# A change to a kernel

A Trainium2 kernel in raw Bass. Each change is traced through the code before it is run; then its result is given, and at the end why.

## The inputs

From the reference program:

~~~python
kernel_name = 'mk_xattn_seq_d4_seqx_r4_80d237'
~~~

The reference program's inputs, by name, type and shape:

~~~text
x: float32 [4, 512, 512]
ctx_2048: float32 [4, 512, 512]
mask_Bx1xSxS2_ff0: float32 [4, 1, 512, 512]
mask_1x1xSxS2_fc1: float32 [1, 1, 512, 512]
mask_Bx1xSxS2_ff1: float32 [4, 1, 512, 512]
L0_xattn_Wq: float32 [512, 512]
L0_xattn_bq: float32 [512]
L0_xattn_Wk: float32 [512, 128]
L0_xattn_bk: float32 [128]
L0_xattn_Wv: float32 [512, 128]
L0_xattn_bv: float32 [128]
L0_xattn_Wo: float32 [512, 512]
L0_xattn_bo: float32 [512]
L0_xattn_gamma: float32 [512]
L0_xattn_beta: float32 [512]
L1_xattn_ln1_s: float32 [512]
L1_xattn_ln1_b: float32 [512]
L1_xattn_w_qkv: float32 [512, 1536]
L1_xattn_b_qkv: float32 [1536]
L1_xattn_w_ao: float32 [512, 512]
L1_xattn_b_ao: float32 [512]
L1_xattn_ln2_s: float32 [512]
L1_xattn_ln2_b: float32 [512]
L1_xattn_w_q: float32 [512, 512]
L1_xattn_b_q: float32 [512]
L1_xattn_w_kv: float32 [512, 1024]
L1_xattn_b_kv: float32 [1024]
L1_xattn_w_co: float32 [512, 512]
L1_xattn_b_co: float32 [512]
L1_xattn_ln3_s: float32 [512]
L1_xattn_ln3_b: float32 [512]
L1_xattn_w1: float32 [512, 2048]
L1_xattn_b1: float32 [2048]
L1_xattn_w2: float32 [2048, 512]
L1_xattn_b2: float32 [512]
L2_xattn_ln1_w: float32 [512]
L2_xattn_ln1_b: float32 [512]
L2_xattn_ln2_w: float32 [512]
L2_xattn_ln2_b: float32 [512]
L2_xattn_maa_x: float32 [512]
L2_xattn_maa_w1: float32 [512, 160]
L2_xattn_maa_w2: float32 [5, 32, 512]
L2_xattn_maa_stack: float32 [1, 5, 512]
L2_xattn_time_decay: float32 [512]
L2_xattn_td_w1: float32 [512, 64]
L2_xattn_td_w2: float32 [64, 512]
L2_xattn_u: float32 [32, 16, 1]
L2_xattn_Wr: float32 [512, 512]
L2_xattn_Wk: float32 [512, 512]
L2_xattn_Wv: float32 [512, 512]
L2_xattn_Wg: float32 [512, 512]
L2_xattn_Wo: float32 [512, 512]
L2_xattn_gn_w: float32 [512]
L2_xattn_gn_b: float32 [512]
L2_xattn_ffn_maa_k: float32 [512]
L2_xattn_ffn_maa_r: float32 [512]
L2_xattn_Wfk: float32 [512, 512]
L2_xattn_Wfr: float32 [512, 512]
L2_xattn_Wfv: float32 [512, 512]
L3_xattn_ln1_w: float32 [512]
L3_xattn_ln1_b: float32 [512]
L3_xattn_ln2_w: float32 [512]
L3_xattn_ln2_b: float32 [512]
L3_xattn_maa_x: float32 [512]
L3_xattn_maa_w1: float32 [512, 160]
L3_xattn_maa_w2: float32 [5, 32, 512]
L3_xattn_maa_stack: float32 [5, 512]
L3_xattn_time_decay: float32 [512]
L3_xattn_decay_w1: float32 [512, 64]
L3_xattn_decay_w2: float32 [64, 512]
L3_xattn_faaaa: float32 [32, 16]
L3_xattn_Wr: float32 [512, 512]
L3_xattn_Wk: float32 [512, 512]
L3_xattn_Wv: float32 [512, 512]
L3_xattn_Wg: float32 [512, 512]
L3_xattn_Wo: float32 [512, 512]
L3_xattn_gn_w: float32 [512]
L3_xattn_gn_b: float32 [512]
L3_xattn_ffn_maa_k: float32 [512]
L3_xattn_ffn_maa_r: float32 [512]
L3_xattn_ffn_Wk: float32 [512, 512]
L3_xattn_ffn_Wr: float32 [512, 512]
L3_xattn_ffn_Wv: float32 [512, 512]
~~~

## The kernel

This version passes the check below. Parts that the changes do not touch are left out, as marked.

~~~python
from contextlib import ExitStack
import concourse.bass as bass
from concourse import mybir
F32 = mybir.dt.float32
F32R = mybir.dt.float32r
ALU = mybir.AluOpType
ACT = mybir.ActivationFunctionType
AX = mybir.AxisListType
P = 128
B, L, H = 4, 512, 512
C = H // P
FFN = 4
WSLOTS = 3
# ... lines 14 to 17 left out
PSLOTS = LAG + 1
VECTORS = ['bq0', 'bk0', 'ln1_s', 'ln1_b', 'bq1', 'bk1', 'ln2_s', 'ln2_b', 'bq2', 'bk2', 'ln3_s', 'ln3_b',
           'b1_0', 'b1_1', 'b1_2', 'b1_3']
RWKV_VECTORS = ['ln1_w', 'ln1_b', 'ln2_w', 'ln2_b', 'maa_x', 'maa_k', 'maa_w', 'maa_v', 'maa_r', 'maa_g',
                'decay', 'u', 'gn_w', 'gn_b', 'ffn_k', 'ffn_r']
for _layer in (2, 3):
    VECTORS += [f'{n}_{_layer}' for n in RWKV_VECTORS]
COL = {n: C * k for k, n in enumerate(VECTORS)}
ROWS = {0: ['bv', 'bo', 'gamma', 'beta'], 1: ['bv', 'b_ao', 'bv2', 'b_co', 'b2']}
NROWS = 4
# ... lines 28 to 34 stand in the diff
class Signal:
    def __init__(self, sem, known):
        self.sem, self.count, self.known, self.marks = sem, 0, known, {}
    def reach(self, *label):
        self.count += 1
        assert label not in self.marks, label
        self.marks[label] = self.count
        return self.sem, 1
    def when(self, *label):
        return self.sem, (self.known[label] if self.known is not None else 1)
class Ring:
    def __init__(self, known):
        self.labels, self.known = [], known
    def take(self, *label):
        self.labels.append(label)
        n = len(self.labels) - 1
        return RING0 + n % RING, self.labels[n - RING] if n >= RING else None
    def bank(self, *label):
        return RING0 + (self.known[label] if self.known is not None else 0) % RING
# ... lines 54 to 60 stand in the diff
    def place(name, shape, offset, dt=F32):
        n = 1
        for s in shape[1:]:
            n *= s
        assert base + offset + 4 * n <= top, (name, offset + 4 * n)
        return nc.alloc_sbuf_tensor_at(name, shape, dt, offset=base + offset), offset + -(-4 * n // 32) * 32
    at = 0
    x, at = place('x', [P, C, H], at)
    ctxT, at = place('ctxT', [P, C, L], at)
    wring, at = place('wring', [P, WSLOTS, C * H], at)
    maskA, at = place('maskA', [P, C, L], at)
    maskB, at = place('maskB', [P, C, L], at)
    neg, at = place('neg', [P, C, L], at)
    khi0, _ = place('khi0', [P, L], at - 4 * C * L, F32R)
    klo0, _ = place('klo0', [P, L], at - 4 * (C - 1) * L, F32R)
    cols, at = place('cols', [P, C * len(VECTORS)], at)
    scaled, at = place('scaled', [P, 3 * C], at)
    ident, at = place('ident', [P, P], at)
    ones_block, at = place('ones_block', [P, P], at)
    permute, at = place('permute', [P, P], at)
    permute_back, at = place('permute_back', [P, P], at)
    gather, at = place('gather', [P, 4, 32], at)
    stats, at = place('stats', [P, C, 6], at)
    moments, at = place('moments', [P, C, 2], at)
    rstd, at = place('rstd', [P, C], at)
    varep, at = place('varep', [P, C], at)
    minus_half, at = place('minus_half', [P, 32], at)
    top_common = at
    rows, at = place('rows', [P, NROWS, H], at)
    srcT, at = place('srcT', [P, C, L], at)
    v1, at = place('v1', [P, C, H], at)
    v0, _ = place('v0', [P, C, 8, 32], at - 8192)
    oT, at = place('oT', [P, C, L], at)
    probs, at = place('probs', [P, PSLOTS, C, L], at)
    xn, _ = place('xn', [P, C, H], at - 4 * PSLOTS * C * L)
    pT, at = place('pT', [P, 4, C, L], at)
    hidden, _ = place('hidden', [P, 2, C, L], at - 4 * 4 * C * L)
    qstack, at = place('qstack', [96, 2, 4, L], at, F32R)
    kstack, at = place('kstack', [96, 2, 4, L], at, F32R)
    split, at = place('split', [P, 2, L], at)
    hi, at = place('hi', [P, 4, L], at, F32R)
    lo, at = place('lo', [P, 4, L], at, F32R)
    row_max, at = place('row_max', [P, PSLOTS, C], at)
    row_sum, at = place('row_sum', [P, PSLOTS, C], at)
    row_inv, at = place('row_inv', [P, PSLOTS, C], at)
    at = top_common
    xa, at = place('xa', [P, C, L + 1], at)
    sx, at = place('sx', [P, C, L], at)
    mix, at = place('mix', [P, 4, C, L], at)
    xn2, _ = place('xn2', [P, C, H], at - 16 * C * L)
    centred, _ = place('centred', [P, C, H], at - 16 * C * L)
    squared, _ = place('squared', [P, C, H], at - 12 * C * L)
    gated, _ = place('gated', [P, C, L], at - 8 * C * L)
    decay, at = place('decay', [P, C, L], at)
    z, at = place('z', [P, 2, L], at)
    tdh, at = place('tdh', [64, L], at)
    kT, at = place('kT', [P, 2, L], at)
    rT, at = place('rT', [P, 2, L], at)
    vT, at = place('vT', [P, 2, L], at)
    vhi, at = place('vhi', [P, 2, L], at, F32R)
    vlo, at = place('vlo', [P, 2, L], at, F32R)
    ruk, at = place('ruk', [P, 2, L], at)
    bonus, at = place('bonus', [P, 2, L], at)
    kvp, at = place('kvp', [P, 3, L], at)
    state, at = place('state', [P, 3, L + 1], at)
    prod, at = place('prod', [P, 3, L], at)
# ... lines 127 to 132 stand in the diff
    ginv, at = place('ginv', [P, C, 32], at)
    with ExitStack() as stack:
        ps = stack.enter_context(nc.psum_tensor('ps', [P, 8, 512], F32))
        sems = {n: stack.enter_context(nc.semaphore(n)) for n in SIGNALS + LOADS + [f'w{i}' for i in range(WSLOTS)]}
        setup_in = stack.enter_context(nc.semaphore('setup_in'))
        sig = {n: Signal(sems[n], (known or {}).get(n)) for n in SIGNALS}
        ring = Ring((known or {}).get('ring'))
        S = sig
        tile_ready, act_emptied, dve_emptied = S['tile_ready'], S['act_emptied'], S['dve_emptied']
        act_done, dve_done, pool_done = S['act_done'], S['dve_done'], S['pool_done']
        def col(name, c):
            return cols[:, COL[name] + c:COL[name] + c + 1]
        with nc.Block() as block:
            @block.sync
            def _(sp):
# ... lines 148 to 154 left out
        with nc.Block() as block:
            @block.gpsimd
            def _(pool):
                pool.memset(minus_half[:, :], -0.5)
            @block.vector
            def _(dve):
# ... lines 161 to 167 left out
        def take(pe, *label):
            bank, before = ring.take(*label)
            if before is not None:
                evac_wait(pe, before)
            return ps[:, bank, :]
        uses = {b: n for n, b in enumerate(BLOCKS)}
        def weights(name):
            return wring[:, uses[name] % WSLOTS, :]
        def w_wait(pe, name):
            n = uses[name]
            pe.wait_ge(sems[f'w{n % WSLOTS}'], 16 * (n // WSLOTS + 1))
        loaded = [0]
        def load_weights(sp, upto, freed):
            while loaded[0] <= uses[upto]:
                n = loaded[0]
                if n >= WSLOTS:
                    sp.wait_ge(*freed(BLOCKS[n - WSLOTS]))
                sp.dma_start(wring[:, n % WSLOTS, :], a['blocks'][n]).then_inc(sems[f'w{n % WSLOTS}'], 16)
                loaded[0] += 1
        LAST = {'kv0': ('v', 0, 3), 'q0': ('q', 0, 3), 'o0': ('out', 0, 3),
                'v1': ('v', 1, 3), 'q1': ('q', 1, 3), 'k1': ('k', 1, 3), 'o1': ('out', 1, 3),
                'v2': ('v', 2, 3), 'q2': ('q', 2, 3), 'k2': ('k', 2, 3), 'o2': ('out', 2, 3)}
# ... lines 190 to 196 stand in the diff
            if name.startswith('down'):
                return S['mlp_ready'].when(name)
            return tile_ready.when(*LAST[name])
        def to_T(pe, tile, w, src, oc, base_=0, fin=None, fcs=range(C), ready=None):
            for fc in fcs:
                if ready is not None:
                    ready(fc)
                m = nc.tensor.matmul(tile, w[:, base_ + fc * H + oc * P:base_ + fc * H + (oc + 1) * P],
                                     src[:, fc, :], start=(fc == 0), stop=(fc == C - 1))
            if C - 1 in fcs:
                m.then_inc(*fin)
        def to_N(pe, tile, w, src, tc, n=H, base_=0, fin=None, ready=None):
            for fc in range(C):
                if ready is not None:
                    ready(fc)
                m = nc.tensor.matmul(tile[:, 0:n], src[:, fc, tc * P:(tc + 1) * P],
                                     w[:, fc * H + base_:fc * H + base_ + n], start=(fc == 0), stop=(fc == C - 1))
            m.then_inc(*fin)
# ... lines 215 to 222 left out
        def dve_norm(dve, tag, out, before, after=None):
# ... lines 224 to 239 left out
        def pe_turn(pe, tag, src, what, wait, matrix=None):
# ... lines 241 to 279 left out
        A2 = Attention(2, 32, 4, 512, 'v2', 0, 'q2', 'k2', 0, cross_src, 'o2', 2, 'bk2', 32.0 ** -0.5, maskA, 2, 3)
        def pe_q(pe, A, g, fcs=range(C), tile=None, ready=None):
            tile = take(pe, 'q', A.tag, g) if tile is None else tile
            to_T(pe, tile, weights(A.qblk), srcT, g, fcs=fcs, ready=ready, fin=tile_ready.reach('q', A.tag, g) if C - 1 in fcs else None)
            return tile
        def pe_k(pe, A, g, fcs=range(C), tile=None, ready=None):
            label = ('k', A.tag) if A.shared else ('k', A.tag, g)
            tile = take(pe, *label) if tile is None else tile
# ... lines 288 to 296 stand in the diff
            w_wait(pe, A.qblk)
            if A.tag == 0:
                pe.wait_ge(sems['xT_in'], 16)
            for g in range(4 if A.shared else 2):
                pe_q(pe, A, g, ready=(lambda fc: pe.wait_ge(*act_emptied.when('lnT', f'ln{A.tag}', fc))) if A.tag > 0 and g == 0 else None)
        def pe_attention(pe, A):
# ... lines 303 to 305 left out
                pe.wait_ge(sems['ctx_in'], 16)
# ... lines 307 to 309 left out
            if t == 1:
                pe_queries(pe, A)
                w_wait(pe, A.kblk)
                pe_k(pe, A, 0)
                pe_k(pe, A, 1)
# ... lines 315 to 320 stand in the diff
                m = n - LAG
                mg, mi = divmod(m, 4)
                vg = mg - 1
                first, final = (vg % 2 == 0, vg % 2 == 1) if A.shared else (True, True)
                if n < A.heads and i == 0:
                    pe.wait_ge(sems[f'stack{g % 2}'], stack_total(A, g))
                for kc in range(C):
# ... lines 328 to 355 left out
                    if not A.shared and g + 2 < A.groups and kc < 2 and i < 2:
                        part = (pe_q, pe_k)[i](pe, A, g + 2, fcs=(2 * kc, 2 * kc + 1), tile=None if kc == 0 else part)
            w_wait(pe, A.oblk)
            for tc in range(C):
                to_N(pe, take(pe, 'out', t, tc), weights(A.oblk), oT, tc, fin=tile_ready.reach('out', t, tc),
                     ready=(lambda fc: pe.wait_ge(*act_done.when('context', t, fc))) if tc == 0 else None)
# ... lines 362 to 366 left out
        for A in (A0, A1, A2):
# ... lines 368 to 421 left out
                act.wait_ge(sems['stack0'], stack_total(A0, 6))
                act.wait_ge(sems['stack1'], stack_total(A0, 7))
# ... lines 424 to 464 left out
                dve.wait_ge(sems['rows_in'], 16 * (t + 1))
# ... lines 466 to 566 left out
        def pool_neg(pool, A):
            pool.wait_ge(sems['mask%d_in' % A.tag], 16)
            if A.tag == 2:
                pool.wait_ge(*dve_done.when('sm', 1, 15, C - 1))
            ins = None
# ... lines 572 to 635 stand in the diff
                if j == 0 and hg > 0:
                    pe.wait_ge(*act_done.when('rec', l, hg - 1))
                pe.wait_ge(*pool_done.when('prod', l, t))
                nc.tensor.matmul(ps[32 * jj:32 * jj + 32, OBANK, :], gather[:, m, :], prod[:, t % 3, :],
                                 start=(m == 0), stop=False, skip_group_check=True).then_inc(*S['reduced'].reach(l, t))
                if j == HS - 1:
# ... lines 642 to 649 stand in the diff
                if t < C * HS:
                    if j == 0:
                        pe.wait_ge(*dve_done.when('vlo', l, hg))
                    if t >= 4:
                        pe.wait_ge(*S['scores_taken'].when('kv', l, t - 4))
# ... lines 655 to 666 stand in the diff
                if c == 0:
                    pe.wait_ge(*act_done.when('rec', l, t))
            pe_turn(pe, l, recT, 'recN', wait, permute_back)
            def wait(pe, c, t):
                if c == 0:
# ... lines 672 to 687 stand in the diff
            for tc in range(C):
                to_N(pe, take(pe, 'fr', l, tc), weights(f'fr_{l}'), mix[:, 2], tc, fin=tile_ready.reach('fr', l, tc))
            w_wait(pe, f'fv_{l}')
            for c in range(C):
                pe.wait_ge(*act_done.when('kk', l, c))
            for tc in range(C):
                to_N(pe, take(pe, 'fv', l, tc), weights(f'fv_{l}'), mix[:, 3], tc, fin=tile_ready.reach('fv', l, tc))
        def dve_rwkv(dve, l):
            def shift_mix(tag, mixes):
                for c in range(C):
                    dve.wait_ge(*act_emptied.when('lnT', tag, c))
                    if c == 0:
                        dve.wait_ge(*pool_done.when('prev', tag))
                    nc.vector.tensor_tensor(sx[:, c, :], xa[:, c, 0:L], xa[:, c, 1:L + 1], ALU.subtract)\
                        .then_inc(*dve_done.reach('sx', tag, c))
                for at_, name, out_label in mixes:
                    for c in range(C):
                        dve.wait_ge(*dve_done.when('sx', tag, c))
                        nc.vector.scalar_tensor_tensor(mix[:, at_, c, :], sx[:, c, :], col(f'{name}_{l}', c),
# ... lines 707 to 714 stand in the diff
                    if name == 'g':
                        dve.wait_ge(*tile_ready.when('td', l))
# ... lines 717 to 723 stand in the diff
                dve.wait_ge(*act_emptied.when('vp', l, hg))
# ... lines 725 to 739 stand in the diff
                if hg >= 2:
                    dve.wait_ge(*S['context_ready'].when('rec', l, hg - 2))
                nc.vector.tensor_tensor(bonus[:, s, :], ps[:, ring.bank('bonus', l, hg), :], vT[:, s, :], ALU.mult)\
                    .then_inc(*dve_emptied.reach('bonus', l, hg))
            heads_in(0)
            dve.wait_ge(*act_done.when('w', l, C - 1))
            dve.wait_ge(sems['s0_in'], 16)
            n = C * HS
            for t in range(n + 1):
# ... lines 749 to 755 left out
                if t >= 1:
# ... lines 757 to 759 left out
                    if u >= 3:
                        dve.wait_ge(*pool_done.when('prod', l, u - 3))
                    nc.vector.tensor_tensor_scan(state[:, u % 3, 1:L + 1], decay[:, ug, :], kvp[:, u % 3, :],
                                                 s0[:, ug, uj:uj + 1], ALU.mult, ALU.add)\
# ... lines 764 to 770 stand in the diff
            def wide(ap):
                return ap.unsqueeze(2).to_broadcast([P, 32, HS])
            for tc in range(C):
                dve.wait_ge(*tile_ready.when('recN', l, tc))
                tile = ps[:, ring.bank('recN', l, tc), :]
                nc.vector.tensor_reduce(gsum[:, tc, :], heads(tile), AX.X, ALU.add).then_inc(*dve_done.reach('gsum', l, tc))
                dve.wait_ge(*dve_done.when('gsum', l, tc))
                nc.vector.scalar_tensor_tensor(heads(centred[:, tc, :]), wide(gsum[:, tc, :]), -1.0 / HS, heads(tile),
                                               ALU.mult, ALU.add)\
                    .then_inc(*dve_emptied.reach('recN', l, tc))
            for tc in range(C):
# ... lines 782 to 791 stand in the diff
                nc.vector.tensor_tensor(gated[:, c, :], squared[:, c, :], gT[:, c, :], ALU.mult)\
                    .then_inc(*dve_done.reach('gated', l, c))
            def add_wo(tc):
                dve.wait_ge(*tile_ready.when('wo', l, tc))
                nc.vector.tensor_tensor(x[:, tc, :], ps[:, ring.bank('wo', l, tc), :], x[:, tc, :], ALU.add)\
                    .then_inc(*dve_emptied.reach('wo', l, tc))
# ... lines 798 to 802 left out
                dve.wait_ge(*tile_ready.when('fv', l, tc))
                nc.vector.tensor_tensor(recT[:, tc, :], ps[:, ring.bank('fv', l, tc), :], gT[:, tc, :], ALU.mult)\
# ... lines 805 to 814 left out
        def act_rwkv(act, l):
            act_norm(act, f'a{l}', xa, f'ln1_w_{l}', f'ln1_b_{l}', shift=1)
            for part, rows_ in enumerate((128, 32)):
                act.wait_ge(*tile_ready.when('z', l, part))
                nc.scalar.activation(z[0:rows_, part, :], ps[0:rows_, ring.bank('z', l, part), :], ACT.Tanh)\
                    .then_inc(*act_emptied.reach('z', l, part))
            act.wait_ge(*tile_ready.when('td', l))
            nc.scalar.activation(tdh[:, :], ps[0:64, ring.bank('td', l), :], ACT.Tanh).then_inc(*act_emptied.reach('td', l))
            for c in range(C):
# ... lines 824 to 832 stand in the diff
                    out = {'k': kT, 'v': vT, 'r': rT}[name]
                    act.wait_ge(*tile_ready.when(f'{name}p', l, hg))
                    if hg >= 2:
                        act.wait_ge(*pool_done.when('prod', l, HS * (hg - 1) - 1))
# ... lines 837 to 855 stand in the diff
                        .then_inc(*act_emptied.reach('gp', l, c))
            act.wait_ge(*S['context_ready'].when('rec', l, C - 1))
            nc.scalar.activation(recT[:, C - 1, :], ps[:, OBANK, :], ACT.Copy).then_inc(*act_done.reach('rec', l, C - 1))
# ... lines 859 to 864 stand in the diff
                    act.wait_ge(*dve_done.when('gsq', l, C - 1))
                nc.scalar.activation(squared[:, c, :], ps[:, ring.bank('gnT', l, c), :], ACT.Identity,
                                     bias=col(f'gn_b_{l}', c), scale=col(f'gn_w_{l}', c))\
                    .then_inc(*act_emptied.reach('gnT', l, c))
            act_norm(act, f'f{l}', xa, f'ln2_w_{l}', f'ln2_b_{l}', shift=1)
            for c in range(C):
                act.wait_ge(*tile_ready.when('fk', l, c))
# ... lines 872 to 875 left out
            for tc in range(C):
                act.wait_ge(*tile_ready.when('fr', l, tc))
                nc.scalar.activation(gT[:, tc, :], ps[:, ring.bank('fr', l, tc), :], ACT.Sigmoid)\
                    .then_inc(*act_emptied.reach('fr', l, tc))
        def pool_rwkv(pool, l):
            def previous(tag, token):
# ... lines 882 to 892 stand in the diff
                pool.wait_ge(*act_done.when('s0', l, t))
                if t >= 3:
# ... lines 895 to 907 stand in the diff
            with nc.Block() as block:
                @block.gpsimd
                def _(pool):
                    for s in sems.values():
                        nc.gpsimd.sem_clear(s)
            with nc.Block() as block:
                @block.tensor
                def _(pe):
                    pe_attention(pe, A0)
                    pe_norm_turn(pe, 'ln1', xn)
                    pe_attention(pe, A1)
# ... lines 919 to 925 stand in the diff
                    def up(i):
                        w_wait(pe, f'up_{i}')
                        for c in range(C):
                            to_T(pe, take(pe, 'up', i, c), weights(f'up_{i}'), srcT, c, fin=tile_ready.reach('up', i, c),
                                 ready=(lambda fc: pe.wait_ge(*act_emptied.when('lnT', 'ln3', fc))) if (i, c) == (0, 0) else None)
# ... lines 931 to 950 left out
                def _(act):
# ... lines 952 to 954 left out
                    act.wait_ge(sems['stack0'], stack_total(A1, 2))
                    act.wait_ge(sems['stack1'], stack_total(A1, 3))
# ... lines 957 to 972 left out
                def _(dve):
# ... lines 974 to 1005 left out
                def _(pool):
                    nc.gpsimd.memset(v0[:, :, :, :], 0.0).then_inc(*pool_done.reach('v0', 'clear'))
                    pool_attention(pool, A0)
                    pool.wait_ge(sems['x_in'], 16)
                    pool.wait_ge(sems['rows_in'], 16)
# ... lines 1011 to 1014 left out
                    pool.wait_ge(sems['rows_in'], 32)
# ... lines 1016 to 1024 left out
                    pool.wait_ge(sems['rows_in'], 48)
# ... lines 1026 to 1029 left out
                def _(sp):
                    def load(dst, src, name):
                        sp.dma_start(dst, src).then_inc(sems[name], 16)
# ... lines 1033 to 1057 left out
                    sp_stack(sp, A2, 0)
                    sp_stack(sp, A2, 1)
                    load_weights(sp, 'o2', freed)
                    sp_stack(sp, A2, 2)
                    sp_stack(sp, A2, 3)
# ... lines 1063 to 1070 stand in the diff
                    sp.wait_ge(sems['out_done'], 16)
    out = {n: s.marks for n, s in sig.items()}
# ... lines 1073 to 1080 left out
def _arrays(v):
# ... lines 1082 to 1087 left out
    blk = {'kv0': _block(np.concatenate([g('Wk'), g('Wv'), np.zeros((H, 256), np.float32)], 1)),
# ... lines 1089 to 1098 left out
    vec |= {'ln1_s': g('ln1_s'), 'ln1_b': g('ln1_b'), 'bq1': b[:H], 'bk1': b[H:2 * H], 'ln2_s': g('ln2_s'),
            'ln2_b': g('ln2_b'), 'bq2': g('b_q'), 'bk2': b2[:H], 'ln3_s': g('ln3_s'), 'ln3_b': g('ln3_b')}
    r1 = [b[2 * H:], g('b_ao'), b2[H:], g('b_co'), g('b2')]
    for i in range(FFN):
# ... lines 1103 to 1108 stand in the diff
        wf = {c: g(f'Wf{c}') if l == 2 else g(f'ffn_W{c}') for c in 'krv'}
# ... lines 1110 to 1119 stand in the diff
        ms = g('maa_stack').reshape(5, H)
        vec |= {f'{n}_{l}': g(n) for n in ('ln1_w', 'ln1_b', 'ln2_w', 'ln2_b', 'maa_x', 'gn_w', 'gn_b')}
# ... lines 1122 to 1127 stand in the diff
    d['ident'] = np.eye(P, dtype=np.float32)
    d['ones_block'] = np.kron(np.eye(HEADS), np.ones((HS, HS))).astype(np.float32)
    perm, gather = np.zeros((P, P), np.float32), np.zeros((P, 4, 32), np.float32)
    for h in range(HEADS):
        for j in range(HS):
# ... lines 1133 to 1144 left out
    for _ in range(2):
# ... lines 1146 to 1151 left out
~~~

## The check

Each version is built for the chip and then run in the instruction-level simulator with its race detector on. The run must end, and the outputs must be finite and agree with the reference within bounds. A version can fail by a data race, a semaphore race, a deadlock, NaN or inf, wrong values, a read of memory that it has not written, or a refusal by the build. The simulator fills memory that was never written with NaN and refuses most reads of bytes that still belong to an earlier tile.

## Change 1, to the kernel above

~~~diff
--- before.py
+++ after.py
@@ -28,7 +28,7 @@
 BLOCKS = ['kv0', 'q0', 'o0', 'q1', 'k1', 'v1', 'o1', 'k2', 'v2', 'q2', 'o2',
           'up_0', 'up_1', 'down_0', 'up_2', 'down_1', 'up_3', 'down_2', 'down_3']
 for _layer in (2, 3):
-    BLOCKS += [f'{n}_{_layer}' for n in ('small', 'maa2', 'k', 'r', 'v', 'g', 'o', 'fk', 'fr', 'fv')]
+    BLOCKS += [f'{n}_{_layer}' for n in ('small', 'k', 'v', 'r', 'g', 'o', 'fk', 'fr', 'fv')]
 SMALL_MAA, SMALL_TD1, SMALL_TD2 = 0, C * 160, C * 224
 HEADS = 8
 HS = 16
@@ -54,7 +54,7 @@
 SIGNALS = ['tile_ready', 'scores_ready', 'context_ready', 'mlp_ready', 'vb_ready', 'reduced',
            'act_emptied', 'dve_emptied', 'exp_done', 'act_done', 'scores_taken', 'dve_done', 'inverse_done',
            'pool_done', 'normalised']
-LOADS = ['x_in', 'xT_in', 'ctx_in', 'rows_in', 'mask0_in', 'mask1_in', 'mask2_in', 's0_in', 'stack0', 'stack1', 'out_done']
+LOADS = ['x_in', 'xT_in', 'ctx_in', 'rows_in', 'mask0_in', 'mask1_in', 'mask2_in', 's0_in', 'mixers_in', 'stack0', 'stack1', 'out_done']
 def build(nc, a, known, samples=B):
     base = -(-nc.sbuf_base // 32) * 32
     top = nc.sbuf_usable_end
@@ -127,6 +127,7 @@
     recT, at = place('recT', [P, C, L], at)
     gT, at = place('gT', [P, C, L], at)
     pick, at = place('pick', [P, HS * P], at, F32R)
+    mixers, at = place('mixers', [P, 2 * H], at)
     s0, at = place('s0', [P, C, HS], at)
     gsum, at = place('gsum', [P, C, 32], at)
     gsq, at = place('gsq', [P, C, 32], at)
@@ -190,7 +191,7 @@
         for i in range(FFN):
             LAST[f'up_{i}'] = ('up', i, 3)
         for l in (2, 3):
-            LAST |= {f'small_{l}': ('decay', l, 3), f'maa2_{l}': ('mix', l, 'g', 3), f'k_{l}': ('kp', l, 3),
+            LAST |= {f'small_{l}': ('decay', l, 3), f'k_{l}': ('kp', l, 3),
                      f'r_{l}': ('rp', l, 3), f'v_{l}': ('vp', l, 3), f'g_{l}': ('gp', l, 3), f'o_{l}': ('wo', l, 3),
                      f'fk_{l}': ('fk', l, 3), f'fr_{l}': ('fr', l, 3), f'fv_{l}': ('fv', l, 3)}
         def freed(name):
@@ -288,9 +289,9 @@
             to_T(pe, tile, weights(A.kblk), A.src, 0 if A.shared else g, base_=A.koff, fcs=fcs, ready=ready,
                  fin=tile_ready.reach(*label) if C - 1 in fcs else None)
             return tile
-        def pe_values(pe, A):
+        def pe_values(pe, A, tiles=range(C)):
             w_wait(pe, A.vblk)
-            for tc in range(C):
+            for tc in tiles:
                 to_N(pe, take(pe, 'v', A.tag, tc), weights(A.vblk), A.src, tc, n=A.vcols, base_=A.voff,
                      fin=tile_ready.reach('v', A.tag, tc))
         def pe_queries(pe, A):
@@ -315,6 +316,7 @@
                 pe_values(pe, A)
             if t == 2:
                 pe_queries(pe, A)
+                pe_values(pe, A, (2, 3))
             part = None
             for n in range(A.heads + LAG + 1):
                 g, i = divmod(n, 4)
@@ -572,64 +574,73 @@
             for qc in range(C):
                 ins = nc.gpsimd.tensor_scalar(neg[:, qc, :], A.mask[:, qc, :], -1.0, 10000.0, ALU.add, ALU.mult)
             ins.then_inc(*pool_done.reach('neg', A.tag))
-        MIXES = ('w', 'k', 'v', 'r', 'g')
         MIX_ROW = {'k': 0, 'w': 1, 'v': 2, 'r': 3, 'g': 4}
         MIX_AT = {'w': 3, 'k': 0, 'v': 1, 'r': 2, 'g': 3}
+        def mix_wait(eng, l, name, c):
+            eng.wait_ge(*(dve_done if c == C - 1 and name != 'g' else pool_done).when('mix', l, name, c))
         def pe_rwkv(pe, l):
             pe_norm_turn(pe, f'a{l}', xn2)
             w_wait(pe, f'small_{l}')
             small = weights(f'small_{l}')
-            for c in range(C):
-                pe.wait_ge(*dve_done.when('xin', l, c))
             for part, (n0, rows_) in enumerate(((0, 128), (128, 32))):
                 tile = take(pe, 'z', l, part)
                 for fc in range(C):
+                    if part == 0:
+                        pe.wait_ge(*dve_done.when('xin', l, fc))
                     m = nc.tensor.matmul(tile[0:rows_, :], small[:, SMALL_MAA + fc * 160 + n0:SMALL_MAA + fc * 160 + n0 + rows_],
                                          mix[:, 0, fc, :], start=(fc == 0), stop=(fc == C - 1))
                 m.then_inc(*tile_ready.reach('z', l, part))
-            w_wait(pe, f'maa2_{l}')
-            maa2 = weights(f'maa2_{l}')
-            for part in range(2):
-                pe.wait_ge(*act_emptied.when('z', l, part))
-            for name in MIXES:
+            pe.wait_ge(sems['mixers_in'], 16 * (l - 1))
+            def mixing(name, c):
                 f = MIX_ROW[name]
                 r, part = (32 * f, 0) if f < 4 else (0, 1)
+                if c == 0:
+                    pe.wait_ge(*act_emptied.when('z', l, part))
+                tile = take(pe, 'mix', l, name, c)
+                nc.tensor.matmul(tile, mixers[r:r + 32, part * H + c * P:part * H + (c + 1) * P], z[r:r + 32, part, :],
+                                 start=True, stop=True).then_inc(*tile_ready.reach('mix', l, name, c))
+            def project(hg, name, fcs=range(C), tile=None):
+                if hg == 0:
+                    w_wait(pe, f'{name}_{l}')
+                tile = take(pe, f'{name}p', l, hg) if tile is None else tile
+                to_T(pe, tile, weights(f'{name}_{l}'), mix[:, MIX_AT[name]], hg, fcs=fcs,
+                     fin=tile_ready.reach(f'{name}p', l, hg) if C - 1 in fcs else None,
+                     ready=(lambda fc: mix_wait(pe, l, name, fc)) if hg == 0 else None)
+                return tile
+            for name in 'wk':
                 for c in range(C):
-                    tile = take(pe, 'mix', l, name, c)
-                    nc.tensor.matmul(tile, maa2[r:r + 32, part * H + c * P:part * H + (c + 1) * P], z[r:r + 32, part, :],
-                                     start=True, stop=True).then_inc(*tile_ready.reach('mix', l, name, c))
-                if name == 'w':
-                    for c in range(C):
-                        pe.wait_ge(*pool_done.when('mix', l, 'w', c))
-                    tile = take(pe, 'td', l)
-                    for fc in range(C):
-                        m = nc.tensor.matmul(tile[0:64, :], small[:, SMALL_TD1 + fc * 64:SMALL_TD1 + (fc + 1) * 64],
-                                             mix[:, MIX_AT['w'], fc, :], start=(fc == 0), stop=(fc == C - 1))
-                    m.then_inc(*tile_ready.reach('td', l))
-                    pe.wait_ge(*act_emptied.when('td', l))
-                    for c in range(C):
-                        tile = take(pe, 'decay', l, c)
-                        nc.tensor.matmul(tile, small[0:64, SMALL_TD2 + c * P:SMALL_TD2 + (c + 1) * P], tdh[:, :],
-                                         start=True, stop=True).then_inc(*tile_ready.reach('decay', l, c))
-            def project(hg, names=('k', 'v', 'r')):
-                for name in names:
-                    if hg == 0:
-                        w_wait(pe, f'{name}_{l}')
-                        for c in range(C):
-                            pe.wait_ge(*pool_done.when('mix', l, name, c))
-                    to_T(pe, take(pe, f'{name}p', l, hg), weights(f'{name}_{l}'), mix[:, MIX_AT[name]], hg,
-                         fin=tile_ready.reach(f'{name}p', l, hg))
+                    mixing(name, c)
+            tile = take(pe, 'td', l)
+            for fc in range(C):
+                mix_wait(pe, l, 'w', fc)
+                m = nc.tensor.matmul(tile[0:64, :], small[:, SMALL_TD1 + fc * 64:SMALL_TD1 + (fc + 1) * 64],
+                                     mix[:, MIX_AT['w'], fc, :], start=(fc == 0), stop=(fc == C - 1))
+            m.then_inc(*tile_ready.reach('td', l))
+            for c in range(C):
+                mixing('v', c)
+            pe.wait_ge(*act_emptied.when('td', l))
+            for c in range(C):
+                tile = take(pe, 'decay', l, c)
+                nc.tensor.matmul(tile, small[0:64, SMALL_TD2 + c * P:SMALL_TD2 + (c + 1) * P], tdh[:, :],
+                                 start=True, stop=True).then_inc(*tile_ready.reach('decay', l, c))
+            project(0, 'k')
+            for c in range(C):
+                mixing('r', c)
+            project(0, 'v')
+            project(0, 'r')
             def bonus_sum(hg):
                 pe.wait_ge(*dve_done.when('ruk', l, hg))
                 tile = take(pe, 'bonus', l, hg)
                 nc.tensor.matmul(tile, ones_block[:, :], ruk[:, hg % 2, :], start=True, stop=True)\
                     .then_inc(*tile_ready.reach('bonus', l, hg))
-            def gate(c):
-                if c == 0:
+            def gate(c, fc, tile):
+                if (c, fc) == (0, 0):
                     w_wait(pe, f'g_{l}')
-                    for cc in range(C):
-                        pe.wait_ge(*pool_done.when('mix', l, 'g', cc))
-                to_T(pe, take(pe, 'gp', l, c), weights(f'g_{l}'), mix[:, MIX_AT['g']], c, fin=tile_ready.reach('gp', l, c))
+                tile = take(pe, 'gp', l, c) if fc == 0 else tile
+                to_T(pe, tile, weights(f'g_{l}'), mix[:, MIX_AT['g']], c, fcs=(fc,),
+                     fin=tile_ready.reach('gp', l, c) if fc == C - 1 else None,
+                     ready=(lambda fc: mix_wait(pe, l, 'g', fc)) if c == 0 else None)
+                return tile
             def reduce(t):
                 hg, j = divmod(t, HS)
                 jj, m = j % 4, j // 4
@@ -642,8 +653,8 @@
                     pe.wait_ge(*dve_emptied.when('bonus', l, hg))
                     nc.tensor.matmul(ps[:, OBANK, :], permute[:, :], bonus[:, hg % 2, :], start=False, stop=True,
                                      skip_group_check=True).then_inc(*S['context_ready'].reach('rec', l, hg))
-            project(0)
             bonus_sum(0)
+            part = None
             lag = 3
             for t in range(C * HS + lag):
                 hg, j = divmod(t, HS)
@@ -655,12 +666,15 @@
                     nc.tensor.matmul(ps[:, t % 4, :], pick[:, j * P:(j + 1) * P], vhi[:, hg % 2, :], start=True, stop=False)
                     nc.tensor.matmul(ps[:, t % 4, :], pick[:, j * P:(j + 1) * P], vlo[:, hg % 2, :], start=False, stop=True)\
                         .then_inc(*S['vb_ready'].reach(l, t))
-                    if j in (3, 6, 9) and hg + 1 < C:
-                        project(hg + 1, {3: 'k', 6: 'v', 9: 'r'}[j])
-                    if j == 14 and hg + 1 < C:
+                    if hg + 1 < C and 1 <= j <= 12:
+                        fc = (j - 1) % 4
+                        part = project(hg + 1, 'kvr'[(j - 1) // 4], (fc,), None if fc == 0 else part)
+                    if hg == 0 and 11 <= j <= 14:
+                        mixing('g', j - 11)
+                    if hg + 1 < C and j == 15:
                         bonus_sum(hg + 1)
-                    if hg == C - 1 and j % 4 == 1:
-                        gate(j // 4)
+                    if hg == C - 1:
+                        part = gate(j // 4, j % 4, part)
                 if t >= lag:
                     reduce(t - lag)
             def wait(pe, c, t):
@@ -672,16 +686,14 @@
                     pe.wait_ge(*dve_done.when('gn', l, t))
             pe_turn(pe, l, centred, 'gnT', wait)
             w_wait(pe, f'o_{l}')
-            for c in range(C):
-                pe.wait_ge(*dve_done.when('gated', l, c))
             for tc in range(C):
-                to_N(pe, take(pe, 'wo', l, tc), weights(f'o_{l}'), gated, tc, fin=tile_ready.reach('wo', l, tc))
+                to_N(pe, take(pe, 'wo', l, tc), weights(f'o_{l}'), gated, tc, fin=tile_ready.reach('wo', l, tc),
+                     ready=(lambda fc: pe.wait_ge(*dve_done.when('gated', l, fc))) if tc == 0 else None)
             pe_norm_turn(pe, f'f{l}', xn2)
             w_wait(pe, f'fk_{l}')
             for c in range(C):
-                pe.wait_ge(*dve_done.when('xk2', l, c))
-            for c in range(C):
-                to_T(pe, take(pe, 'fk', l, c), weights(f'fk_{l}'), mix[:, 1], c, fin=tile_ready.reach('fk', l, c))
+                to_T(pe, take(pe, 'fk', l, c), weights(f'fk_{l}'), mix[:, 1], c, fin=tile_ready.reach('fk', l, c),
+                     ready=(lambda fc: pe.wait_ge(*dve_done.when('xk2', l, fc))) if c == 0 else None)
             w_wait(pe, f'fr_{l}')
             for c in range(C):
                 pe.wait_ge(*dve_done.when('xr2', l, c))
@@ -707,8 +719,8 @@
                                                        xa[:, c, 1:L + 1], ALU.mult, ALU.add)\
                             .then_inc(*dve_done.reach(out_label, l, c))
             shift_mix(f'a{l}', ((0, 'maa_x', 'xin'),))
-            def mixed(name):
-                for c in range(C):
+            def mixed(name, chunks=range(C)):
+                for c in chunks:
                     dve.wait_ge(*tile_ready.when('mix', l, name, c))
                     if name == 'k':
                         dve.wait_ge(*tile_ready.when('z', l, 1))
@@ -717,7 +729,11 @@
                     nc.vector.scalar_tensor_tensor(mix[:, MIX_AT[name], c, :], ps[:, ring.bank('mix', l, name, c), :],
                                                    col(f'maa_{name}_{l}', c), sx[:, c, :], ALU.add, ALU.mult)\
                         .then_inc(*dve_emptied.reach('mix', l, name, c))
-            for name in MIXES:
+                    if c == C - 1 and name != 'g':
+                        dve.wait_ge(*dve_emptied.when('mix', l, name, c))
+                        m = mix[:, MIX_AT[name], c, :]
+                        nc.vector.tensor_tensor(m, m, xa[:, c, 1:L + 1], ALU.add).then_inc(*dve_done.reach('mix', l, name, c))
+            for name in 'wkvr':
                 mixed(name)
             def heads_in(hg):
                 s = hg % 2
@@ -725,15 +741,15 @@
                 if hg >= 2:
                     dve.wait_ge(*S['vb_ready'].when(l, HS * (hg - 1) - 1))
                 nc.vector.tensor_copy(vhi[:, s, :], vT[:, s, :]).then_inc(*dve_done.reach('vhi', l, hg))
+                dve.wait_ge(*dve_done.when('vhi', l, hg))
+                nc.vector.tensor_tensor(vlo[:, s, :], vT[:, s, :], vhi[:, s, :].bitcast(F32), ALU.subtract)\
+                    .then_inc(*dve_done.reach('vlo', l, hg))
                 dve.wait_ge(*act_emptied.when('rp', l, hg))
                 dve.wait_ge(*act_emptied.when('kp', l, hg))
                 if hg >= 2:
                     dve.wait_ge(*tile_ready.when('bonus', l, hg - 2))
                 nc.vector.scalar_tensor_tensor(ruk[:, s, :], rT[:, s, :], col(f'u_{l}', hg), kT[:, s, :], ALU.mult, ALU.mult)\
                     .then_inc(*dve_done.reach('ruk', l, hg))
-                dve.wait_ge(*dve_done.when('vhi', l, hg))
-                nc.vector.tensor_tensor(vlo[:, s, :], vT[:, s, :], vhi[:, s, :].bitcast(F32), ALU.subtract)\
-                    .then_inc(*dve_done.reach('vlo', l, hg))
             def bonus_out(hg):
                 s = hg % 2
                 dve.wait_ge(*tile_ready.when('bonus', l, hg))
@@ -764,7 +780,9 @@
                         .then_inc(*dve_done.reach('scan', l, u))
                 if t < n and j == 1:
                     bonus_out(hg)
-                if t < n and j == 12 and hg + 1 < C:
+                if t < n and hg == 0 and j >= 12:
+                    mixed('g', (j - 12,))
+                if t < n and j == 14 and hg + 1 < C:
                     heads_in(hg + 1)
             def heads(ap):
                 return ap.rearrange('p (h j) -> p h j', j=HS)
@@ -782,10 +800,24 @@
                 dve.wait_ge(*act_done.when('gsq', l, tc))
                 nc.vector.tensor_reduce(gsq[:, tc, :], heads(squared[:, tc, :]), AX.X, ALU.add)\
                     .then_inc(*dve_done.reach('gsq', l, tc))
+            def small_step(what, *before):
+                for w in before:
+                    dve.wait_ge(*w)
+                return dve_done.reach(what, l)
+            fin = small_step('gvar', *(dve_done.when('gsq', l, tc) for tc in range(C)))
+            nc.vector.tensor_scalar(gsq[:, :, :], gsq[:, :, :], 1.0 / HS, 1e-5, ALU.mult, ALU.add).then_inc(*fin)
+            fin = small_step('root_inverse', act_done.when('root', l))
+            nc.vector.reciprocal(ginv[:, :, :], gsum[:, :, :]).then_inc(*fin)
+            fin = small_step('root_other', dve_done.when('root_inverse', l))
+            nc.vector.tensor_tensor(ginv[:, :, :], gsq[:, :, :], ginv[:, :, :], ALU.mult).then_inc(*fin)
+            fin = small_step('root_twice', dve_done.when('root_other', l))
+            nc.vector.tensor_tensor(ginv[:, :, :], ginv[:, :, :], gsum[:, :, :], ALU.add).then_inc(*fin)
+            fin = small_step('ginv', dve_done.when('root_twice', l))
+            nc.vector.reciprocal(ginv[:, :, :], ginv[:, :, :]).then_inc(*fin)
+            dve.wait_ge(*dve_done.when('ginv', l))
             for tc in range(C):
-                dve.wait_ge(*pool_done.when('ginv', l, tc))
-                nc.vector.tensor_tensor(heads(centred[:, tc, :]), heads(centred[:, tc, :]), wide(ginv[:, tc, :]), ALU.mult)\
-                    .then_inc(*dve_done.reach('gn', l, tc))
+                nc.vector.scalar_tensor_tensor(heads(centred[:, tc, :]), heads(centred[:, tc, :]), 2.0, wide(ginv[:, tc, :]),
+                                               ALU.mult, ALU.mult).then_inc(*dve_done.reach('gn', l, tc))
             for c in range(C):
                 dve.wait_ge(*act_emptied.when('gnT', l, c))
                 dve.wait_ge(*act_emptied.when('gp', l, c))
@@ -824,9 +856,6 @@
                 act.wait_ge(*tile_ready.when('decay', l, c))
                 nc.scalar.activation(decay[:, c, :], ps[:, ring.bank('decay', l, c), :], ACT.Exp, bias=col(f'decay_{l}', c))\
                     .then_inc(*act_emptied.reach('decay', l, c))
-            for c in range(C):
-                act.wait_ge(*act_emptied.when('decay', l, c))
-                nc.scalar.activation(decay[:, c, :], decay[:, c, :], ACT.Exp, scale=-1.0).then_inc(*act_done.reach('w', l, c))
             def heads_in(hg, names=('k', 'v', 'r')):
                 s = hg % 2
                 for name in names:
@@ -837,19 +866,23 @@
                         act.wait_ge(*dve_emptied.when('bonus', l, hg - 2))
                     nc.scalar.activation(out[:, s, :], ps[:, ring.bank(f'{name}p', l, hg), :], ACT.Copy)\
                         .then_inc(*act_emptied.reach(f'{name}p', l, hg))
-            heads_in(0)
+            heads_in(0, 'k')
+            for c in range(C):
+                act.wait_ge(*act_emptied.when('decay', l, c))
+                nc.scalar.activation(decay[:, c, :], decay[:, c, :], ACT.Exp, scale=-1.0).then_inc(*act_done.reach('w', l, c))
+            heads_in(0, 'vr')
             act.wait_ge(sems['s0_in'], 16)
             for t in range(C * HS):
                 hg, j = divmod(t, HS)
                 if t >= 3:
                     act.wait_ge(*pool_done.when('prod', l, t - 3))
                 nc.scalar.activation(state[:, t % 3, 0:1], s0[:, hg, j:j + 1], ACT.Copy).then_inc(*act_done.reach('s0', l, t))
-                if j in (3, 6, 9) and hg + 1 < C:
-                    heads_in(hg + 1, {3: 'k', 6: 'v', 9: 'r'}[j])
+                if j in (5, 9, 13) and hg + 1 < C:
+                    heads_in(hg + 1, 'kvr'[j // 4 - 1])
                 if j == 4 and hg > 0:
                     act.wait_ge(*S['context_ready'].when('rec', l, hg - 1))
                     nc.scalar.activation(recT[:, hg - 1, :], ps[:, OBANK, :], ACT.Copy).then_inc(*act_done.reach('rec', l, hg - 1))
-                if hg == C - 1 and j % 4 == 2:
+                if hg == C - 1 and j % 4 == 3:
                     c = j // 4
                     act.wait_ge(*tile_ready.when('gp', l, c))
                     nc.scalar.activation(gT[:, c, :], ps[:, ring.bank('gp', l, c), :], ACT.Silu)\
@@ -859,6 +892,8 @@
             for tc in range(C):
                 act.wait_ge(*dve_emptied.when('recN', l, tc))
                 nc.scalar.activation(squared[:, tc, :], centred[:, tc, :], ACT.Square).then_inc(*act_done.reach('gsq', l, tc))
+            act.wait_ge(*dve_done.when('gvar', l))
+            nc.scalar.activation(gsum[:, :, :], gsq[:, :, :], ACT.Sqrt).then_inc(*act_done.reach('root', l))
             for c in range(C):
                 act.wait_ge(*tile_ready.when('gnT', l, c))
                 if c == 0:
@@ -882,11 +917,13 @@
                 nc.gpsimd.tensor_copy(xa[:, :, 0:1], ctxT[:, :, token:token + 1]).then_inc(*pool_done.reach('prev', tag))
             pool_norm(pool, f'a{l}', 1e-5)
             previous(f'a{l}', 1)
-            for name in MIXES:
-                for c in range(C):
-                    pool.wait_ge(*dve_emptied.when('mix', l, name, c))
-                    m = mix[:, MIX_AT[name], c, :]
-                    nc.gpsimd.tensor_tensor(m, m, xa[:, c, 1:L + 1], ALU.add).then_inc(*pool_done.reach('mix', l, name, c))
+            def add_xa(name, c):
+                pool.wait_ge(*dve_emptied.when('mix', l, name, c))
+                m = mix[:, MIX_AT[name], c, :]
+                nc.gpsimd.tensor_tensor(m, m, xa[:, c, 1:L + 1], ALU.add).then_inc(*pool_done.reach('mix', l, name, c))
+            for name in 'wkvr':
+                for c in range(C - 1):
+                    add_xa(name, c)
             for t in range(C * HS):
                 hg, j = divmod(t, HS)
                 pool.wait_ge(*dve_done.when('scan', l, t))
@@ -895,13 +932,8 @@
                     pool.wait_ge(*S['reduced'].when(l, t - 3))
                 nc.gpsimd.tensor_tensor(prod[:, t % 3, :], state[:, t % 3, 0:L], rT[:, hg % 2, :], ALU.mult)\
                     .then_inc(*pool_done.reach('prod', l, t))
-            for tc in range(C):
-                pool.wait_ge(*dve_done.when('gsq', l, tc))
-                nc.gpsimd.tensor_scalar(gsq[:, tc, :], gsq[:, tc, :], 1.0 / HS, 1e-5, ALU.mult, ALU.add)\
-                    .then_inc(*pool_done.reach('gvar', l, tc))
-                pool.wait_ge(*pool_done.when('gvar', l, tc))
-                nc.gpsimd.tensor_tensor(ginv[:, tc, :], gsq[:, tc, :], minus_half[:, 0:32], ALU.pow)\
-                    .then_inc(*pool_done.reach('ginv', l, tc))
+                if hg == 0 and j >= 12:
+                    add_xa('g', j - 12)
             pool_norm(pool, f'f{l}', 1e-5)
             previous(f'f{l}', 0)
         with nc.Fori(0, samples) as b:
@@ -919,7 +951,7 @@
                     w_wait(pe, A2.kblk)
                     pe_k(pe, A2, 0)
                     pe_k(pe, A2, 1)
-                    pe_values(pe, A2)
+                    pe_values(pe, A2, (0, 1))
                     pe_norm_turn(pe, 'ln2', xn)
                     pe_attention(pe, A2)
                     pe_norm_turn(pe, 'ln3', xn)
@@ -1063,8 +1095,11 @@
                     load_weights(sp, 'down_3', freed)
                     sp.wait_ge(*dve_done.when('x', 1, C - 1))
                     load(s0[:, :, :], a['ctx'][b, 2:2 + HS, :].rearrange('(c r) (q j) -> (r q) c j', c=C, j=HS), 's0_in')
-                    for l in (2, 3):
-                        load_weights(sp, f'fv_{l}', freed)
+                    load(mixers[:, :], a['mixers'][0], 'mixers_in')
+                    load_weights(sp, 'fv_2', freed)
+                    sp.wait_ge(*tile_ready.when('mix', 2, 'g', C - 1))
+                    load(mixers[:, :], a['mixers'][1], 'mixers_in')
+                    load_weights(sp, 'fv_3', freed)
                     fin = dve_done.when('x', 3, C - 1)
                     sp.wait_ge(*fin)
                     sp.dma_start(a['out'][b].rearrange('(c p) t -> p c t', p=P), x[:, :, :]).then_inc(sems['out_done'], 16)
@@ -1103,6 +1138,7 @@
         s = slice(i * H, (i + 1) * H)
         blk |= {f'up_{i}': _block(g('w1')[:, s]), f'down_{i}': _block(g('w2')[s])}
         vec[f'b1_{i}'] = g('b1')[s]
+    mixers = np.zeros((2, P, 2 * H), np.float32)
     for l in (2, 3):
         g = lambda n: v[f'L{l}_xattn_' + n]
         td, u = ('td', 'u') if l == 2 else ('decay', 'faaaa')
@@ -1110,10 +1146,9 @@
         small = _block(g('maa_w1'))
         small[:, SMALL_TD1:SMALL_TD2] = _block(g(f'{td}_w1'))[:, :SMALL_TD2 - SMALL_TD1]
         small[:64, SMALL_TD2:SMALL_TD2 + H] = g(f'{td}_w2')
-        maa2 = np.zeros((P, C * H), np.float32)
-        maa2[:, :H] = g('maa_w2')[:4].reshape(P, H)
-        maa2[:32, H:2 * H] = g('maa_w2')[4]
-        blk |= {f'small_{l}': small, f'maa2_{l}': maa2}
+        blk[f'small_{l}'] = small
+        mixers[l - 2, :, :H] = g('maa_w2')[:4].reshape(P, H)
+        mixers[l - 2, :32, H:] = g('maa_w2')[4]
         for n, w in (('k', g('Wk')), ('r', g('Wr')), ('v', g('Wv')), ('g', g('Wg')), ('o', g('Wo')),
                      ('fk', wf['k']), ('fr', wf['r']), ('fv', wf['v'])):
             blk[f'{n}_{l}'] = _block(w.T)
@@ -1122,6 +1157,7 @@
         vec |= {f'maa_{n}_{l}': ms[i] for i, n in enumerate('kwvrg')}
         vec |= {f'decay_{l}': g('time_decay'), f'u_{l}': g(u).reshape(H), f'ffn_k_{l}': g('ffn_maa_k'),
                 f'ffn_r_{l}': g('ffn_maa_r')}
+    d['mixers'] = mixers
     d['blocks'] = np.stack([blk[n] for n in BLOCKS])
     d['cols'] = np.stack([vec[n] for n in VECTORS]).reshape(len(VECTORS), C, P).transpose(2, 0, 1).reshape(P, -1)
     d['rows0'], d['rows1'] = np.stack(r0), np.stack(r1)
~~~

### Trace

1. Hunks in order:
   - `BLOCKS` loses `maa2` and puts v before r. `mixers_in` and the buffer `mixers` [P, 1024] appear. `LAST` drops maa2.
   - `pe_values` takes a tile list. A2 computes v tiles 0,1 before the ln2 turn and 2,3 after its queries.
   - `pe_rwkv` gets per-chunk waits, a new order of mixing, td, decay and projections, split projections inside the token loop, and g mixing at hg 0, j 11..14.
   - Vector adds `xa` for chunk 3 of w,k,v,r, moves vlo before ruk, mixes g at j>=12, runs `heads_in` at j=14, and takes over the group-norm inverse with a Scalar `Sqrt`.
   - Scalar moves the second exp between k and v,r evacuation, and shifts j to 5,9,13 and 3 mod 4.
   - Pool keeps the other adds and loses gvar/ginv.
   - Sync loads `mixers` twice. The host builds `mixers`.

2. Space. The common part is 65536 + 3712 = 69248 bytes. The RWKV part up to `pick` is 135232, `mixers` ends at 139328, s0 at 139584, and gsum, gsq and ginv end at 141120. The total is 210368. Usable size is about 208 KiB = 212992, so about 2.6 KB remain before the base. The attention side with PSLOTS=3 would reach 212800, above this; LAG is left out. Space does not look like a failure.

3. Do the bytes of `mixers` still belong to attention at the load? With PSLOTS=3 they lie in `lo` (135168..143360). Sync first waits for `dve_done.when('x', 1, C - 1)`, the end of layer 1, as the s0 load does. The A2 splitting that uses `lo` feeds that result.

4. Second load of `mixers`. It follows `sp.wait_ge(*tile_ready.when('mix', 2, 'g', C - 1))`, the last read of layer 2. PE waits `16 * (l - 1)`: 16, then 32. The first DMA is complete before the second is issued, so no mixed counts can pass. Sync first loads through fv_2, which needs only wo tiles of layer 2, so there is no cycle. Both reads and writes are [128,1024] fp32.

5. Weight ring of 3. r takes small's slot after ('decay', l, 3); g takes k's after ('kp', l, 3), issued at t=36; o waits for v, fk for r. PE needs g at t=48. small_3 waits for fk_2. This order agrees with PE's new order k, v, r, g.

6. Mix adds: who completes each chunk? Pool runs c=0..2 for w,k,v,r, and Vector runs c=3 after its own `dve_emptied` wait. g is all Pool. `mix_wait` selects exactly so. Vector's g write over mix[3] still waits for td.

7. PSUM ring before the loop, supposing 3 banks (four vb banks and OBANK taken): z0,z1,w0-3,k0-3,td,v0-3,decay0-3,kp0,r0-3,vp0,rp0,bonus0. r2 needs kp0 emptied. Scalar runs `heads_in(0, 'k')` right after the four decay exps, without needing r. v2 needs td emptied, which Scalar does before decay. r3 needs r0 emptied by Vector, which has only w,k,v before it. No cycle here.

8. First loop block. kp1 is taken at t=1 (needs vp0), vp1 at 5 (rp0), rp1 at 9 (bonus0, Vector t=1), g0 at 11 (kp1, Scalar t=5), g1 at 12 (vp1, Scalar t=9), g2 at 13 (rp1, Scalar t=13), g3 at 14 (g0, Vector t=12), bonus1 at 15 (g1, Vector t=13). Scalar t=13 needs prod 10, which needs reduced 7, issued by PE at t=10. Vector t=14 needs g2 from PE t=13 and rp1 from Scalar t=13. PE t=15 waits for ruk 1 from Vector t=14, which needs only vb 14. Pool's g add after prod 15 needs Vector t=15 and mix g3 from PE t=14. It drains.

9. Do split accumulations damage each other? The rp1 group spans j=9..12; g0 and g1 go to the other two ring banks. The Trainium skill's PSUM page says `first_mm` clears bits only in its own bank and written quadrants. OBANK and the vb banks are separate, so the partial sums survive.

10. Middle and last blocks. kp2 at t=17 needs g2; rp2 at 25 needs bonus1 (Vector t=17). At hg=3, gp0..3 are taken at t=48,52,56,60, needing kp3, vp3, rp3 and bonus3, all emptied by t=49. Scalar empties gp0 at t=51, where PE finishes it before `reduce(48)`. Rec 2 is read by Scalar at t=52, which needs prod 49; PE's `reduce(48)` waits for it while vb 49..51 are already issued. Fine.

11. Vector reorder. vlo writes after its wait for vhi and after the existing `vb_ready` wait for hg-2. ruk keeps its rp, kp and bonus waits. kT, rT and vT slot reuse waits for prod HS*(hg-1)-1 remain.

12. Group norm. gvar waits for all gsq. Scalar writes `gsum` after gvar; the centred readers of gsum were waited for through recN. Each small step waits for the one before, which matters because the Trainium skill's VectorE page says a same-engine read-after-write needs a semaphore. Numerically ginv = 1/(var/root + root), times 2, is one refinement of 1/sqrt. Variance plus 1e-5 stays positive. Operands are fp32 in SBUF.

13. Removed Pool waits on gsq: does `previous` now run early? It stands after `pool_norm`, whose body is left out; the column's old readers are the sx operations, before the scan that the last prod waits for. That order holds.

14. A2 values. PE now goes k0,k1,v0,v1, ln2 turn, q0,q1,v2,v3. Would an evacuator wait for v2 before doing what the turn needs? If Scalar emptied v0..v3 ahead of lnT, or Vector ahead of the ln2 normalisation, there would be a deadlock. Those bodies are left out. v2's source persists, since `pe_k` reads `A.src` in the loop. The weight slot is held until ('v',2,3), and o2 and q2 do not need it. In ring terms v3 needs q0 emptied; the emptier is unseen. Nothing printed shows a cycle.

15. Per-chunk waits in wo, fk and z cover each chunk at the first tile; later tiles follow in PE order. DRAM registration of `mixers` is left out.

16. No printed line yields a fault. The riskiest new access is the reload of `mixers`, closed by the wait for ('mix', 2, 'g', C - 1). The residual risk is a deadlock around the split A2 values, then the unseen space base. The forecast is a pass.

Verdict before the run: it passes the check (chance of passing: 70 in 100).

### Result

The version passed the check.

## Why change 1 passed

A near version deadlocked:

~~~text
DeadlockException: Deadlock detected!
simulate(): machine quiescent with 19 timeline(s) still parked — deadlock:
  core 0 I-10796: parked on SemWait { wait: SyncWait { sync_type: semaphore, id: 100, ant_name: Some("tile_ready"), wait_mode: sem_ge_imm, wait_value: Some(367), wait_reg: None }, receive_overhead_ns: 0 }
  core 0 I-3413: parked on SemWait { wait: SyncWait { sync_type: semaphore, id: 128, ant_name: Some("w2"), wait_mode: sem_ge_imm, wait_value: Some(128), wait_reg: None }, receive_overhead_ns: 12 }
[cut]
~~~

From that version to this one (the hunks that bear on the fault; 5 others are left out):

~~~diff
--- before.py
+++ after.py
@@ -29,5 +29,5 @@
           'up_0', 'up_1', 'down_0', 'up_2', 'down_1', 'up_3', 'down_2', 'down_3']
 for _layer in (2, 3):
-    BLOCKS += [f'{n}_{_layer}' for n in ('small', 'maa2', 'k', 'r', 'v', 'g', 'o', 'fk', 'fr', 'fv')]
+    BLOCKS += [f'{n}_{_layer}' for n in ('small', 'k', 'v', 'r', 'g', 'o', 'fk', 'fr', 'fv')]
 SMALL_MAA, SMALL_TD1, SMALL_TD2 = 0, C * 160, C * 224
 HEADS = 8
@@ -191,5 +192,5 @@
             LAST[f'up_{i}'] = ('up', i, 3)
         for l in (2, 3):
-            LAST |= {f'small_{l}': ('decay', l, 3), f'maa2_{l}': ('mix', l, 'g', 3), f'k_{l}': ('kp', l, 3),
+            LAST |= {f'small_{l}': ('decay', l, 3), f'k_{l}': ('kp', l, 3),
                      f'r_{l}': ('rp', l, 3), f'v_{l}': ('vp', l, 3), f'g_{l}': ('gp', l, 3), f'o_{l}': ('wo', l, 3),
                      f'fk_{l}': ('fk', l, 3), f'fr_{l}': ('fr', l, 3), f'fv_{l}': ('fv', l, 3)}
@@ -590,6 +591,5 @@
                                          mix[:, 0, fc, :], start=(fc == 0), stop=(fc == C - 1))
                 m.then_inc(*tile_ready.reach('z', l, part))
-            w_wait(pe, f'maa2_{l}')
-            maa2 = weights(f'maa2_{l}')
+            pe.wait_ge(sems['mixers_in'], 16 * (l - 1))
             def mixing(name, c):
                 f = MIX_ROW[name]
@@ -598,5 +598,5 @@
                     pe.wait_ge(*act_emptied.when('z', l, part))
                 tile = take(pe, 'mix', l, name, c)
-                nc.tensor.matmul(tile, maa2[r:r + 32, part * H + c * P:part * H + (c + 1) * P], z[r:r + 32, part, :],
+                nc.tensor.matmul(tile, mixers[r:r + 32, part * H + c * P:part * H + (c + 1) * P], z[r:r + 32, part, :],
                                  start=True, stop=True).then_inc(*tile_ready.reach('mix', l, name, c))
             def project(hg, name, fcs=range(C), tile=None):
@@ -1096,6 +1096,9 @@
                     sp.wait_ge(*dve_done.when('x', 1, C - 1))
                     load(s0[:, :, :], a['ctx'][b, 2:2 + HS, :].rearrange('(c r) (q j) -> (r q) c j', c=C, j=HS), 's0_in')
-                    for l in (2, 3):
-                        load_weights(sp, f'fv_{l}', freed)
+                    load(mixers[:, :], a['mixers'][0], 'mixers_in')
+                    load_weights(sp, 'fv_2', freed)
+                    sp.wait_ge(*tile_ready.when('mix', 2, 'g', C - 1))
+                    load(mixers[:, :], a['mixers'][1], 'mixers_in')
+                    load_weights(sp, 'fv_3', freed)
                     fin = dve_done.when('x', 3, C - 1)
                     sp.wait_ge(*fin)
~~~

The riskiest place is the weight ring, because the last `mixing('g', ...)` matmuls now run inside the token loop, after `project(0, 'v')`. Code rule: with `WSLOTS = 3`, block n loads only after block n-3 is freed.

In the near version `small_2`, `maa2_2`, `k`, `r`, `v` are blocks 19 to 23. Block 23 needs slot 2 and waits for `w2` to reach 16 * (23 // 3 + 1) = 128, exactly the printed value. That slot holds `maa2_2` (block 20), which `LAST` frees at `('mix', l, 'g', 3)`. PE stops in `w_wait` for v before it can issue that matmul, and sync waits for that matmul's `tile_ready` mark before it loads v. The parked `tile_ready` wait at 367 is likely this mark; its number is not printed.

Here `pe.wait_ge(sems['mixers_in'], 16 * (l - 1))` and the separate `mixers` buffer take those weights out of the ring. `small`, `k`, `v`, `r`, `g` become blocks 19 to 23. r waits for `('decay', l, 3)` and g for `('kp', l, 3)`, both issued before PE asks for the new block. Only the second `mixers` load waits for mix g, and it stands after `load_weights(sp, 'fv_2', freed)`.

The old kernel kept `maa2` in the ring safely, since `for name in MIXES:` finished g before `project(0)`.

On a chip. No chip run of this version is shown, and a pass in the simulator leaves that open.

The trace in hindsight. The forecast was right. Steps 5 and 4 decided it: ring order, then the reload placed after `fv_2`.

False words:
- Step 4, "Both reads and writes are [128,1024] fp32": the load is, but each matmul reads a 32 by 128 slice.
- Step 8, "needs only vb 14": Vector at t=14 also waits for prod 10, besides the g2 and rp1 that the step itself lists.
- Step 10, "needing kp3, vp3, rp3 and bonus3": with the supposed three banks, gp0 to gp3 need vp3, rp3, bonus3 and gp0. gp0 is emptied at t=51, before t=60, so the step's end stands.

Steps 7 to 10 rest on a supposed ring size; steps 2, 13 and 14 partly on left-out lines. The pass settles the space and split-values doubts for this check.

To carry over. When the last use of a ring-held weight block moves later in an engine's program, check that no block reusing its slot is awaited on that engine before that use. Work out the slot and semaphore value of each such block.
